# A change to a kernel

A Trainium2 kernel in raw Bass. Each change is traced through the code before it is run; then its result is given, and at the end why.

## The inputs

From the reference program:

~~~python
kernel_name = 'mk_conv_preact_d2_conv_nhwc64_85dc10'
_drawn_inputs = setup_inputs
def setup_inputs(seed: int = 0):
    np.random.seed(seed)
    _w = jnp.asarray
    def _rec_inputs():
        import jax
        import jax.numpy as jnp
        _gk = jax.random.key(seed)
        x = -0.000125 + 0.9999 * jax.random.normal(jax.random.fold_in(_gk, 1), (8, 256, 256, 64), jnp.float32)
        return x
    x = _rec_inputs()
    def _L0_conv_setup():
        import jax, jax.numpy as jnp
        import numpy as np
        MODES = 16
        DIMS = 2
        WIDTH = 64
        key = jax.random.key(seed)
        k1, k2, k3, k4 = jax.random.split(key, 4)
        scale = 1.0 / (np.sqrt(2.0) * WIDTH * WIDTH)
        bound = np.sqrt(1.0 / WIDTH)
        x = jax.random.normal(k1, (8, 256, 256, WIDTH), dtype=jnp.float32)
        conv = scale * jax.random.normal(k2, (2, MODES, MODES, WIDTH, WIDTH), dtype=jnp.float32)
        skip_kernel = jax.random.uniform(k3, (WIDTH, WIDTH), minval=-bound, maxval=bound, dtype=jnp.float32)
        skip_bias = jax.random.uniform(k4, (WIDTH,), minval=-bound, maxval=bound, dtype=jnp.float32)
        return {'x': x, 'conv': conv, 'skip_kernel': skip_kernel, 'skip_bias': skip_bias}
    _L0_conv_all = _L0_conv_setup()
    _L0_conv_in = {k: v for k, v in _L0_conv_all.items() if k in ('conv', 'skip_kernel', 'skip_bias', )}
    del _L0_conv_all
    def _L1_conv_setup():
        import jax, jax.numpy as jnp
        import numpy as np
        def _complex_matmul_2d(a, w):
            wr, wi = (w[..., 0], w[..., 1])
            ar, ai = (jnp.real(a), jnp.imag(a))
            out_r = jnp.einsum('bixy,ioxy->boxy', ar, wr) - jnp.einsum('bixy,ioxy->boxy', ai, wi)
            out_i = jnp.einsum('bixy,ioxy->boxy', ai, wr) + jnp.einsum('bixy,ioxy->boxy', ar, wi)
            return out_r + 1j * out_i
        key = jax.random.key(seed)
        ks = jax.random.split(key, 5)
        B, M, N, C, NM = (16, 256, 256, 64, 32)
        x = jax.random.normal(ks[0], (B, M, N, C), dtype=jnp.float32)
        fw_scale = 1.0 / (C * C) ** 0.5 * 0.5
        fw1 = jax.random.normal(ks[1], (C, C, NM, NM, 2), dtype=jnp.float32) * fw_scale
        fw2 = jax.random.normal(ks[2], (C, C, NM, NM, 2), dtype=jnp.float32) * fw_scale
        W = jax.random.normal(ks[3], (C, C), dtype=jnp.float32) * (1.0 / C ** 0.5)
        b = jnp.zeros((C,), dtype=jnp.float32)
        return {'x': x, 'fw1': fw1, 'fw2': fw2, 'W': W, 'b': b}
    _L1_conv_all = _L1_conv_setup()
    _L1_conv_in = {k: v for k, v in _L1_conv_all.items() if k in ('fw1', 'fw2', 'W', 'b', )}
    del _L1_conv_all
    return {
        "x": x,
        "L0_conv_conv": _L0_conv_in["conv"],
        "L0_conv_skip_kernel": _L0_conv_in["skip_kernel"],
        "L0_conv_skip_bias": _L0_conv_in["skip_bias"],
        "L1_conv_fw1": _L1_conv_in["fw1"],
        "L1_conv_fw2": _L1_conv_in["fw2"],
        "L1_conv_W": _L1_conv_in["W"],
        "L1_conv_b": _L1_conv_in["b"],
    }
def setup_inputs(seed=0):
    import zlib
    import numpy as np
    out = dict(_drawn_inputs(seed))
    spreads = {'L1_conv_b': (0.0, 0.1)}
    factors = {'L0_conv_conv': 200.0, 'L1_conv_fw1': 200.0, 'L1_conv_fw2': 200.0, 'L1_conv_W': 200.0}
    for name, (base, spread) in spreads.items():
        noise = np.random.default_rng([zlib.crc32(name.encode()), seed]).standard_normal(out[name].shape)
        drawn = base * np.exp(spread * noise) if base else spread * noise
        out[name] = jnp.asarray(drawn.astype(out[name].dtype))
    for name, factor in factors.items():
        out[name] = (out[name] * factor).astype(out[name].dtype)
    return out
~~~

## The kernel

This version passes the check below. Parts that the changes do not touch are left out, as marked.

~~~python
from contextlib import ExitStack
import numpy as np
import concourse.bass as bass
from concourse import mybir
F32 = mybir.dt.float32
F16 = mybir.dt.float16
ALU = mybir.AluOpType
ACT = mybir.ActivationFunctionType
AX = mybir.AxisListType
N = 256
C = 64
P = 128
# ... lines 13 to 20 left out
KC = 4
OH = C // 2
class Memory:
    def __init__(self, nc):
        self.nc, self.stack = nc, ExitStack()
    def sb(self, name, shape, dt=F32):
        return self.stack.enter_context(self.nc.sbuf_tensor(name, shape, dt))
    def ps(self, name, shape, dt=F32):
        return self.stack.enter_context(self.nc.psum_tensor(name, shape, dt))
# ... lines 30 to 35 left out
def load_constants(nc, pairs):
    with Memory(nc) as m:
        landed = m.sem("constants_landed")
        with nc.Block() as block:
            @block.sync
            def _(sp):
# ... lines 42 to 44 left out
def pass_1(nc, B, x, modes_x, gram, rows_dft, cols_dft, eye):
    with Memory(nc) as m:
        stage = [[m.sb(f"stage{s}_{i}", [P, CW, C]) for i in range(QUADS)] for s in range(2)]
        parts = [m.sb(f"parts{s}", [P, QUADS, CW, 2 * C], F16) for s in range(2)]
        rows = [m.sb(f"rows{i}", [P, C, P]) for i in range(2)]
        turned = m.sb("rows_turned", [P, P, C])
        modes = m.sb("modes", [P, K1 // 2, 2 * K1])
        row_ps = [m.ps(f"row_ps{i}", [P, ROW_W, C]) for i in range(2)]
        gram_ps = m.ps("gram_ps", [P, 512])
        turn_ps = [m.ps(f"turn_ps{i}", [P, TURN_C, P]) for i in range(2)]
        mode_ps = [m.ps(f"mode_ps{i}", [P, K1 // 4, 2 * K1]) for i in range(2)]
        landed = [[m.sem(f"stage_landed{s}_{i}") for i in range(QUADS)] for s in range(2)]
# ... lines 57 to 80 left out
        def _(sp):
            with sp.Fori(0, B) as b:
                for t in range(STEPS):
                    for i in range(QUADS):
                        hh, blk = divmod(i, 2)
                        sp.wait_ge(low, (b * STEPS + t) * QUADS + i + 1)
                        sp.dma_start(
                            stage[t % 2][i][:, :, :],
                            x[bass.ds(b, 1), hh * P:(hh + 1) * P, blk * P + t * CW:blk * P + (t + 1) * CW, :]
# ... lines 90 to 93 left out
        def _(act):
# ... lines 95 to 106 left out
            def take_turn(b, s):
# ... lines 108 to 111 left out
                nc.scalar.activation(turned[:, :, c:c + TURN_C], turn_ps[0][:, :, :].rearrange("p c n -> p n c"),
# ... lines 113 to 118 left out
            def store_modes(b, last):
                act.wait_ge(modes_taken, 2 * b + 4)
                for q in range(2):
                    dst = modes_x[b:b + 1] if last else modes_x[bass.ds(b, 1), :, :, :, :]
# ... lines 123 to 154 left out
        def _(dve):
# ... lines 156 to 163 left out
            def split(b, t, i):
                dve.wait_ge(high, (b * STEPS + t) * QUADS + i + 1)
                v = parts[t % 2]
                nc.vector.tensor_tensor(v[:, i, :, C:2 * C], stage[t % 2][i][:, :, :], v[:, i, :, 0:C],
                                        ALU.subtract).then_inc(low, 1)
# ... lines 169 to 175 left out
            def take_turn(b, s):
# ... lines 177 to 180 left out
                nc.vector.tensor_copy(turned[:, :, c:c + TURN_C],
                                      turn_ps[1][:, :, :].rearrange("p c n -> p n c")).then_inc(turn_taken[1], 1)
            def take_gram(b):
                dve.wait_ge(parts_used, (b + 1) * STEPS + 2)
                nc.vector.tensor_copy(gram[:, bass.ds(b, 1), :].rearrange("p o c -> p (o c)"),
                                      gram_ps[:, 0:2 * C]).then_inc(gram_taken, 1)
            def take_modes(b):
                dve.wait_ge(modes_ready, 2 * b + 3)
                dve.wait_ge(modes_stored, 32 * b + 1)
                nc.vector.tensor_scalar(modes[:, K1 // 4:, :], mode_ps[1][:, :, :], 1 / 256, None,
                                        ALU.mult).then_inc(modes_taken, 1)
# ... lines 192 to 218 left out
        def _(pe):
            def row_products(b, t, half):
                pe.wait_ge(rows_taken[half], b * STEPS + t + 1)
                v = parts[t % 2]
                n = 0
                for hh in range(HALVES):
                    if half == 0:
                        pe.wait_ge(low, (b * STEPS + t) * QUADS + 2 * (hh + 1) + 2 * QUADS)
                    for p, q in ((0, 0), (0, 1), (1, 0)):
                        for blk in range(2):
                            last = nc.tensor.matmul(
                                row_ps[half][blk * C:(blk + 1) * C, :, :], rows_dft[:, hh, q, :],
                                v[:, 2 * hh + blk, half * ROW_W:(half + 1) * ROW_W, p * C:(p + 1) * C],
# ... lines 232 to 234 left out
            def gram_products(b, t, half):
                if t == 0 and half == 0:
                    pe.wait_ge(gram_taken, b + 1)
                for w in range(half * ROW_W, (half + 1) * ROW_W):
                    for hh in range(HALVES):
                        first = (t, w, hh) == (0, 0, 0)
                        final = (t, w, hh) == (STEPS - 1, CW - 1, HALVES - 1)
                        for blk in range(2):
                            col = parts[t % 2][:, 2 * hh + blk, w, :]
                            last = nc.tensor.matmul(gram_ps[blk * C:(blk + 1) * C, 0:2 * C], col[:, 0:C], col,
                                                    start=first, stop=final)
                if half == 1:
# ... lines 247 to 257 left out
            def columns(b, s):
# ... lines 259 to 261 left out
                for kp in range(s * KP_STEP, (s + 1) * KP_STEP):
# ... lines 263 to 266 left out
                    for blk in range(2):
                        for ri in range(2):
                            at = blk * C + ri * K1 + 2 * kp
                            last = nc.tensor.matmul(mode_ps[i][:, j, :],
                                                    turned[:, at:at + 2, :].rearrange("p k c -> p (k c)"),
# ... lines 272 to 275 left out
            def image(b, parity, lag, last):
                for t in range(STEPS):
                    for half in range(2):
                        row_products(b, t, half)
                        gram_products(b, t, half)
                        s = 2 * t + half
# ... lines 282 to 295 left out
def norm_0(nc, B, gram, apply, modes_x, planes_d, x1_modes, fw, fw_first, w):
    MODES = K0 * K0
    MC = 64
    MB = 32
    XB = 8
    xm = x1_modes
    with Memory(nc) as m:
# ... lines 303 to 310 left out
        A = m.sb("A", [P, B, C])
# ... lines 312 to 320 left out
        xm_parts = [m.sb(f"xm_parts{i}", [C, 2, 512], F16) for i in range(2)]
        plane_parts = m.sb("plane_parts", [B * K0, 3, 2, K0, C], F16)
        zeros = m.sb("zeros", [B * (K1 - K0), (ROWS - COS_0) * C], F16)
        ps_products = m.ps("ps_products", [P, 512])
        ps_small = m.ps("ps_small", [P, 512])
        ps_mix = [m.ps(f"ps_mix{i}", [P, 512]) for i in range(2)]
        ps_apply = [m.ps(f"ps_apply{i}", [P, 512]) for i in range(2)]
        ps_plane = [m.ps(f"ps_plane{i}", [P, XB, C]) for i in range(2)]
# ... lines 329 to 343 left out
        apply_ready = m.sem("apply_ready")
# ... lines 345 to 355 left out
        zeroed = m.sem("plane_zeroed")
# ... lines 357 to 361 left out
        BANKS = MODES // MB
# ... lines 363 to 372 left out
        def _(sp):
# ... lines 374 to 386 left out
            for g in range(2):
                for first, row, plane in ((0, COS_0, g), (1, SIN_0, g + 1)):
                    sp.wait_ge(plane_split, 2 * (plane + 1))
                    for part in range(2):
                        sp.dma_start(planes_d[:, part, g, 0:K0, row:row + K0 - first, :].rearrange("b y k c -> b y (k c)"),
                                     plane_parts[:, plane, part, first:, :].rearrange("p k c -> p (k c)"),
                                     ).then_inc(planes_stored, 16)
            for i in range(2):
                sp.wait_ge(x1_ready[i], B // 2)
            sp.wait_ge(planes_stored, 16 * 8)
            sp.wait_ge(fw_landed, 32)
        @block.gpsimd
# ... lines 399 to 407 stand in the diff
                                   zeros[:, :]).then_inc(zeros_stored, 16)
            for t in range(6):
                pool.wait_ge(plane_taken, 2 * (t + 1))
                high, low = plane_slots(t)
                nc.gpsimd.tensor_tensor(low, planes[t % 2][:, :, :], high, ALU.subtract).then_inc(plane_split, 1)
            pool.wait_ge(zeros_stored, 16 * 4)
        @block.scalar
        def _(act):
            for b in range(B):
                act.dma_start(xm[C:, b, 0:K0, :, :], modes_x[b, :, 0:K0]).then_inc(modes_landed, 16)
            for n in range(2):
                act.wait_ge(var_ready, n + 1)
# ... lines 420 to 426 left out
                def high(t):
                    nc.scalar.activation(xm_parts[t % 2][:, 0, :], piece(t), ACT.Copy, scale=1 / 16).then_inc(xm_high, 1)
# ... lines 429 to 431 left out
                for t in range(PIECES):
                    act.wait_ge(U_ready, t + 1)
                    nc.scalar.activation(piece(t), ps_apply[t % 2][0:C, :], ACT.Copy).then_inc(U_taken, 1)
# ... lines 435 to 443 left out
        def _(dve):
            count = [0]
            def step(ins):
                count[0] += 1
                ins.then_inc(chain, 1)
                dve.wait_ge(chain, count[0])
            def norm(n, rows):
                dve.wait_ge(means_ready, n + 1)
                step(nc.vector.tensor_copy(means[0:rows, :, :].rearrange("p s b -> p (s b)"), ps_small[0:rows, 0:2 * B]))
                step(nc.vector.tensor_tensor(var[0:rows, :], means[0:rows, 0, :], means[0:rows, 0, :], ALU.mult))
                step(nc.vector.tensor_tensor(var[0:rows, :], means[0:rows, 1, :], var[0:rows, :], ALU.subtract))
                nc.vector.tensor_scalar(var[0:rows, :], var[0:rows, :], 0.0, EPS, ALU.max, ALU.add).then_inc(var_ready, 1)
                dve.wait_ge(std_ready, n + 1)
                step(nc.vector.reciprocal(rstd[0:rows, :], std[0:rows, :]))
                step(nc.vector.tensor_tensor(std[0:rows, :], rstd[0:rows, :], rstd[0:rows, :], ALU.mult))
                step(nc.vector.tensor_tensor(std[0:rows, :], std[0:rows, :], var[0:rows, :], ALU.mult))
                step(nc.vector.tensor_scalar(std[0:rows, :], std[0:rows, :], -0.5, 1.5, ALU.mult, ALU.add))
                step(nc.vector.tensor_tensor(rstd[0:rows, :], rstd[0:rows, :], std[0:rows, :], ALU.mult))
                nc.vector.scalar_tensor_tensor(out=shift[0:rows, :], in0=means[0:rows, 0, :], scalar=-1.0,
                                               in1=rstd[0:rows, :], op0=ALU.mult, op1=ALU.mult).then_inc(shift_ready, 1)
                dve.wait_ge(shift_ready, n + 1)
            dve.wait_ge(products_ready, 1)
            step(nc.vector.tensor_copy(products[:, :, :].rearrange("p b c -> p (b c)"), ps_products[:, 0:B * C]))
            for b in range(B):
                ins = nc.vector.tensor_tensor(scratch[:, b, :], products[:, b, :], w["eye_twice"][:, :], ALU.mult)
            step(ins)
            step(nc.vector.tensor_reduce(sums[:, 1, :], scratch[:, :, :], AX.X, ALU.add))
            step(nc.vector.tensor_scalar(sums[:, 1, :], sums[:, 1, :], 1 / N / N, None, ALU.mult))
            dve.wait_ge(modes_landed, 32 * B)
            nc.vector.tensor_scalar(sums[:, 0, :], xm[:, :, 0, 0, 0], 1 / N, None, ALU.mult).then_inc(sums_ready, 1)
            norm(0, P)
            for b in range(B):
                ins = nc.vector.scalar_tensor_tensor(out=A[:, b, :], in0=w["skip"][:, :], scalar=rstd[:, b:b + 1],
                                                     in1=w["eye_twice"][:, :], op0=ALU.mult, op1=ALU.add)
            ins.then_inc(A_ready, 1)
            for b in range(B):
                for d in range(2):
                    rows = slice(d * C, (d + 1) * C)
                    for r in range(2):
                        src = xm[rows, b, 0:K0, r if d == 0 else 1 - r, 0:K0]
                        dst = mixed_in[rows, :, r, b].rearrange("p (x y) -> p x y", x=K0)
                        nc.vector.tensor_scalar(dst, src, rstd[rows, b:b + 1], -1.0 if (d, r) == (1, 0) else 1.0,
                                                ALU.mult, ALU.mult)
            dve.wait_ge(const_ready, 1)
            step(nc.vector.tensor_scalar(const[:, :], ps_small[0:C, 64:64 + B], w["skip_bias"][:, 0:1], float(N),
                                         ALU.add, ALU.mult))
            for d in range(2):
                rows = slice(d * C, (d + 1) * C)
                ins = nc.vector.scalar_tensor_tensor(out=mixed_in[rows, 0, d, :], in0=shift[rows, :], scalar=float(N),
# ... lines 493 to 506 stand in the diff
            for t in range(BANKS):
                for n in pieces_of(t):
                    dve.wait_ge(xm_high, n + 1)
                    v = xm_parts[n % 2]
                    nc.vector.scalar_tensor_tensor(out=v[:, 1, :], in0=piece(n), scalar=1 / 16, in1=v[:, 0, :],
                                                   op0=ALU.mult, op1=ALU.subtract).then_inc(xm_split, 1)
                dve.wait_ge(mix_ready, t + 1)
                for odd in range(2):
                    v = ps_mix[t % 2][odd * C:(odd + 1) * C, 0:MB * B].rearrange("p (k r b) -> p k r b", r=2, b=B)
                    for r in range(2):
                        for x0 in range(MB // K0):
                            modes = v[:, x0 * K0 // 2:(x0 + 1) * K0 // 2, r, :].rearrange("p k b -> p b k")
                            nc.vector.tensor_copy(S[:, r, t * MB // K0 + x0, :, odd::2], modes)
                            ins = nc.vector.tensor_scalar(S_weighted[:, r, t * MB // K0 + x0, :, odd::2], modes, 2.0, None,
                                                          ALU.mult)
                ins.then_inc(mix_taken, 1)
            dve.wait_ge(mix_taken, BANKS)
            step(nc.vector.tensor_tensor(S[:, 0, 0, :, 0], S[:, 0, 0, :, 0], const[:, :], ALU.add))
# ... lines 525 to 527 left out
            step(nc.vector.tensor_copy(S_weighted[:, :, :, :, 0], S[:, :, :, :, 0]))
            step(nc.vector.tensor_scalar(flat(S_real), flat(S_weighted), 0.5, None, ALU.mult))
            nc.vector.tensor_copy(S_real[:, 0, 0, :, 0], S[:, 0, 0, :, 0])
            step(nc.vector.memset(S_real[:, 1, 0, :, 0], 0.0))
            dve.wait_ge(U_taken, 4 * B)
            for b in range(B):
                for r in range(2):
                    ins = nc.vector.tensor_tensor(xm[0:C, b, 0:K0, r, 0:K0], xm[0:C, b, 0:K0, r, 0:K0],
                                                  S_real[:, r, :, b, :], ALU.add)
            step(ins)
            for b in range(B):
                for r in range(2):
                    ins = nc.vector.scalar_tensor_tensor(out=S_real[:, r, :, b, :], in0=xm[0:C, b, 0:K0, r, 0:K0],
                                                         scalar=2.0, in1=S_real[:, r, :, b, :], op0=ALU.mult,
                                                         op1=ALU.subtract)
            step(ins)
            step(nc.vector.tensor_tensor(flat(S_real), flat(S_real), flat(S_weighted), ALU.mult))
            step(nc.vector.tensor_reduce(cross_sum[:, :], S_real[:, :, :, :, :].rearrange("p r x b y -> p b (r x) y"),
                                         AX.XY, ALU.add))
            dve.wait_ge(square_ready, 1)
            step(nc.vector.tensor_tensor(cross_sum[:, :], cross_sum[:, :], ps_small[0:C, 128:128 + B], ALU.add))
            nc.vector.tensor_scalar(sums[0:C, 0, :], xm[0:C, :, 0, 0, 0], 1 / N, None, ALU.mult).then_inc(sums_ready, 1)
            nc.vector.tensor_scalar(sums[0:C, 1, :], cross_sum[:, :], 1 / N / N, None, ALU.mult).then_inc(sums_ready, 1)
            norm(1, C)
            nc.vector.scalar_tensor_tensor(out=xm[0:C, :, 0, 0, 0], in0=means[0:C, 0, :], scalar=float(-N),
                                           in1=xm[0:C, :, 0, 0, 0], op0=ALU.mult, op1=ALU.add).then_inc(centered, 1)
            dve.wait_ge(centered, 1)
            for b in range(0, B, 2):
                v = xm[0:C, b, :, :, :].rearrange("p x r y -> p (x r y)")
                nc.vector.tensor_scalar(v, v, rstd[0:C, b:b + 1], None, ALU.mult).then_inc(x1_ready[0], 1)
        @block.tensor
        def _(pe):
# ... lines 560 to 562 left out
            last.then_inc(products_ready, 1)
            pe.wait_ge(sums_ready, 1)
            nc.tensor.matmul(ps_small[:, 0:2 * B], w["pair_mean"][:, :], sums[:, :, :].rearrange("p s b -> p (s b)"),
                             start=True, stop=True).then_inc(means_ready, 1)
            pe.wait_ge(shift_ready, 1)
            nc.tensor.matmul(ps_small[0:C, 64:64 + B], w["skip"][0:C, :], shift[0:C, :],
                             start=True, stop=True).then_inc(const_ready, 1)
            pe.wait_ge(A_ready, 1)
            for b in range(B):
                last = nc.tensor.matmul(ps_products[0:C, b * C:(b + 1) * C], products[0:C, b, :], A[0:C, b, :],
                                        start=True, stop=True)
            last.then_inc(GA_ready, 1)
# ... lines 575 to 586 stand in the diff
            for t in range(BANKS):
                k = t * MB // MC
                if t * MB % MC == 0:
                    pe.wait_ge(weights_landed[k % 2], 32 * (k // 2 + 1))
                if t >= 2:
                    pe.wait_ge(mix_taken, t - 1)
                for j in range(MB):
                    mode = t * MB + j
                    last = nc.tensor.matmul(ps_mix[t % 2][j % 2 * C:(j % 2 + 1) * C, j // 2 * 2 * B:(j // 2 + 1) * 2 * B],
                                            weights[k % 2][:, mode % MC, :],
                                            mixed_in[:, mode, :, :].rearrange("p r b -> p (r b)"),
                                            start=True, stop=True)
# ... lines 599 to 623 left out
def mixing_1(nc, B, x1_modes, fw, fw_first, mixed):
    SL = 2
    MG = K1 // 4
# ... lines 627 to 629 left out
    BANKS = 4
    TURN = 8
    with Memory(nc) as m:
# ... lines 633 to 636 left out
        ps = [m.ps(f"mix_ps{i}", [P, MG, 2 * OH]) for i in range(BANKS)]
        landed = [m.sem(f"fw_landed{i}") for i in range(SL)]
        zeroed = m.sem("zeroed")
# ... lines 640 to 657 left out
        def _(sp):
# ... lines 659 to 676 left out
        def _(act):
# ... lines 678 to 695 left out
        def _(pool):
# ... lines 697 to 701 left out
            for i in range(KC):
                nc.gpsimd.memset(blocks[i][0:C, 1, :, :, :], 0.0).then_inc(zeroed, 1)
                place(i)
            nc.gpsimd.memset(zeros[:, :], 0.0).then_inc(zeroed, 1)
            pool.wait_ge(zeroed, KC + 1)
# ... lines 707 to 714 left out
        def _(pe):
            with pe.Fori(0, K1 // TURN) as t:
                for i in range(TURN // KC):
                    for part in range(PASSES):
                        n = i * PASSES + part
                        pe.wait_ge(landed[n % SL], 32 * (t * (TURN // KC * PASSES // SL) + n // SL + 1))
                        for k in range(KC):
                            step = n * KC + k
                            if part == 0:
                                pe.wait_ge(placed_0, t * TURN + i * KC + k + 1)
                                pe.wait_ge(placed_1, t * TURN + i * KC + k + 1)
                                if step < KC:
                                    pe.wait_ge(zeroed, k + 1)
                                    pe.wait_ge(zeroed_1, k + 1)
                            pe.wait_ge(taken, t * (TURN * PASSES) + step + 1)
                            for g in range(MG):
                                for j in range(4):
                                    y = MG * j + g
                                    last = nc.tensor.matmul(
                                        ps[step % BANKS][32 * j:32 * j + R, g, :],
# ... lines 735 to 738 left out
        def quadrants():
            return [slice(32 * j, 32 * j + R) for j in range(4)] if R < 32 else [slice(0, P)]
        @block.vector
        def _(dve):
# ... lines 743 to 752 left out
            for chunk in range(CHUNKS_1):
# ... lines 754 to 757 left out
                for part in range(PASSES):
                    for k in range(KC):
                        step = part * KC + k
                        dve.wait_ge(ready, chunk * CHUNK_STEPS + step + 1)
                        for rows in quadrants():
                            last = nc.vector.tensor_copy(out[i][rows, :, k, part * 2 * OH:(part + 1) * 2 * OH],
                                                         ps[step % BANKS][rows, :, :])
# ... lines 765 to 771 left out
S1 = slice(2, P, 4)
C1_AGAIN = slice(3, P, 4)
C0 = slice(0, P, 8)
S0 = slice(1, P - 8, 8)
C1_FIRST = P - 7
def spread(j, n):
    return slice(j, j + 8 * (n - 1) + 1, 8)
PARTS_IN = 8
def relay_part(nc, D, by_channel, n):
    part = slice(n * C // PARTS_IN, (n + 1) * C // PARTS_IN)
    v = by_channel[:, part, :]
# ... lines 783 to 789 left out
def project_1(nc, B, mixed, planes_d, w, D, by_channel, planes_landed, planes_turned):
    Q = K1 // 4 + 1
    STEP = 3
# ... lines 793 to 796 left out
    with Memory(nc) as m:
# ... lines 798 to 800 left out
        turned = [m.sb(f"turned{i}", [P, STEP, P]) for i in range(2)]
        out = [m.sb(f"project_out{i}", [P, 2, 2, 2, Q, C], F16) for i in range(2)]
        ps_turn = [m.ps(f"ps_turn{i}", [P, STEP, P]) for i in range(2)]
        ps_out = [m.ps(f"ps_out{i}", [P, STEP, 2, C]) for i in range(4)]
# ... lines 805 to 843 left out
        def _(sp):
# ... lines 845 to 854 left out
        def _(pool):
            for b in range(B):
# ... lines 857 to 861 left out
                if 2 <= b < 2 + PARTS_IN // 2:
                    for n in range(2 * (b - 2), 2 * (b - 1)):
                        relay_part(nc, D, by_channel, n).then_inc(planes_turned, 1)
# ... lines 865 to 867 left out
        def _(dve):
            def combine(b):
# ... lines 870 to 873 left out
                for f in range(2):
                    nc.vector.tensor_tensor(T[f][:, :, 0, :], v[:, f, 0, :, :, 0], v[:, f, 1, :, :, 1],
                                            ALU.subtract).then_inc(combined, 1)
                    nc.vector.tensor_tensor(T[f][:, :, 1, :], v[:, f, 0, :, :, 1], v[:, f, 1, :, :, 0],
                                            ALU.add).then_inc(combined, 1)
            def add_up(b):
# ... lines 880 to 882 left out
                for h, op in enumerate((ALU.add, ALU.subtract)):
# ... lines 884 to 892 left out
            for b in range(B):
                for s in range(STEPS):
# ... lines 895 to 897 left out
                    for g in range(2):
                        last = nc.vector.scalar_tensor_tensor(out=low[:, g], in0=ps_out[n % 4][:, :, g, :],
                                                              scalar=PROJECT_SCALE, in1=high[:, g], op0=ALU.mult,
                                                              op1=ALU.subtract)
# ... lines 902 to 907 left out
        def _(pe):
# ... lines 909 to 920 left out
            for n in range(B * STEPS):
# ... lines 922 to 926 left out
                for j in range(STEP):
                    h = (n % STEPS * STEP + j) // Q
                    first = n % STEPS == 0 and j == 0
                    last = nc.tensor.matmul(ps_out[n % 4][:, j, :, :].rearrange("p a c -> p (a c)"),
                                            turned[n % 2][:, j, :], w["project"][:, h, :], start=True, stop=not first)
# ... lines 932 to 936 left out
        def _(act):
            def take_turn(n):
# ... lines 939 to 941 left out
                nc.scalar.activation(turned[n % 2][:, :, :], ps_turn[n % 2][:, :, :], ACT.Copy).then_inc(turn_taken, 1)
# ... lines 943 to 960 left out
WB = 128
BLOCKS = N // WB
COPIES = 7
W2 = 32
UW = 8
UNITS = W2 // UW
CHUNKS = HALVES * N // W2
U = CHUNKS * UNITS
UB = U // BLOCKS
X_SLOTS = 4
Y_SLOTS = 4
GC = 4
GROUPS_2 = C // GC
LAST_TABLES = ("eye", "waves_w", "waves_h1", "waves_h0")
TURN_GROUPS = 2
PARTS_2 = GROUPS_2 // TURN_GROUPS
TILE_SHAPE = [P, WB // UW, C, UW]
def pass_2(nc, B, x, y, apply, planes, w, D, by_channel, planes_landed, planes_turned):
    with Memory(nc) as m:
        high_tile = [m.sb(f"high_tile{t}", TILE_SHAPE, F16) for t in range(BLOCKS)]
        low_tile = [m.sb(f"low_tile{t}", TILE_SHAPE, F16) for t in range(BLOCKS)]
        tile_0 = [m.sb(f"tile_0{t}", TILE_SHAPE, F16) for t in range(BLOCKS)]
        x_in = [m.sb(f"x_in{i}", [P, W2, C]) for i in range(X_SLOTS)]
# ... lines 984 to 993 stand in the diff
        col_taken = m.sem("col_taken")
        tiles_filled = m.sem("tiles_filled")
        x_landed = [m.sem(f"x_landed{i}") for i in range(X_SLOTS)]
        turn_ready = m.sem("x_turn_ready")
        turn_high = m.sem("x_turn_high")
        turn_split = m.sem("x_turn_split")
        wave_ready = m.sem("wave_ready")
        relu_ready = m.sem("relu_ready")
        y_ready = m.sem("y_ready")
        y_done = m.sem("y_done")
        y_stored = [m.sem(f"y_stored{i}") for i in range(Y_SLOTS)]
        block = m.stack.enter_context(nc.Block())
        def chunk_at(ch):
            return ch // HALVES, ch % HALVES
# ... lines 1008 to 1010 left out
        def group_number(b, t, g):
            return (b * BLOCKS + t) * GROUPS_2 + g
        @block.sync
        def _(sp):
            def load(b, ch):
                wq, hh = chunk_at(ch)
                sp.wait_ge(turn_ready, (b * CHUNKS + ch + 1) * UNITS)
                sp.dma_start(x_in[ch % X_SLOTS][:, :, :],
                             x[bass.ds(b, 1), hh * P:(hh + 1) * P, wq * W2:(wq + 1) * W2, :]
                             .rearrange("o h w c -> h (o w) c")).then_inc(x_landed[ch % X_SLOTS], 16)
            def load_planes(b):
                v = planes[bass.ds(b, 1)].rearrange("o q g y k c -> (o q g y) k c")
                sp.wait_ge(planes_turned, PARTS_2 * b)
                sp.dma_start(D[:, :, :], v).then_inc(planes_landed, 16)
            def fill_tiles(b, t):
                sp.wait_ge(col_taken, group_number(b, t, GROUPS_2 - 1) + 3)
                high, low, zero = high_tile[t], low_tile[t], tile_0[t]
                for dst, src in ((low[C1_AGAIN], high[S1]),
                                 (zero[spread(0, K0)], high[C0]), (zero[spread(1, K0 - 1)], high[S0]),
                                 (zero[spread(2, K0)], low[C0]), (zero[spread(3, K0 - 1)], low[S0]),
                                 (zero[spread(4, K0 - 1)], high[spread(8, K0 - 1)]), (zero[spread(5, K0 - 1)], high[S0])):
                    sp.dma_start(dst, src).then_inc(tiles_filled, 16)
            def image(b, last):
                for ch in range(CHUNKS):
                    wq, hh = chunk_at(ch)
                    sp.wait_ge(y_done, b * U + (ch + 1) * UNITS + 2)
                    sp.dma_start(y[bass.ds(b, 1), hh * P:(hh + 1) * P, wq * W2:(wq + 1) * W2, :]
                                 .rearrange("o h w c -> h (o w) c"),
                                 y_out[ch % Y_SLOTS][:, :, :]).then_inc(y_stored[ch % Y_SLOTS], 16)
                    if ch + X_SLOTS < CHUNKS:
                        load(b, ch + X_SLOTS)
                    elif not last:
                        load(b + 1, ch + X_SLOTS - CHUNKS)
                    if (ch + 1) * UNITS == GROUPS_2:
# ... lines 1045 to 1047 left out
                    if (ch + 1) * UNITS == UB + GROUPS_2 and not last:
                        fill_tiles(b + 1, 0)
            for i in range(Y_SLOTS):
                sp.sem_inc(y_stored[i], 1)
            for n in range(X_SLOTS):
                load(0, n)
            sp.wait_ge(tiles_cleared, BLOCKS)
            fill_tiles(0, 0)
            for b in range(B):
                image(b, b == B - 1)
            for i in range(Y_SLOTS):
                sp.wait_ge(y_stored[i], 16 * B * CHUNKS // Y_SLOTS + 1)
# ... lines 1060 to 1066 stand in the diff
                nc.gpsimd.memset(tile_0[t][:, :, :, :], 0.0).then_inc(tiles_cleared, 1)
            for b in range(1, B):
                pool.wait_ge(planes_landed, 16 * (b + 1))
                pool.wait_ge(col_ready, group_number(b - 1, BLOCKS - 1, GROUPS_2 - 1) + 1)
                for n in range(PARTS_2):
                    relay_part(nc, D, by_channel, n).then_inc(planes_turned, 1)
        @block.scalar
        def _(act):
            def columns(b, t, g):
                act.wait_ge(col_ready, group_number(b, t, g) + 1)
                nc.scalar.activation(columns_of(high_tile[t], g), column_bank(g), ACT.Copy, scale=1 / 16).then_inc(col_high, 1)
            def split(b, u):
                act.wait_ge(turn_ready, b * U + u + 1 + X_SLOTS * UNITS)
                act.wait_ge(y_ready, b * U + u + 1)
                nc.scalar.activation(turned[u % 2][:, 0, :, :], ps_turn[u % 2][:, :, :], ACT.Copy).then_inc(turn_high, 1)
            def image(b, last):
                for u in range(U):
                    if u + 1 < U:
                        split(b, u + 1)
                    elif not last:
# ... lines 1087 to 1093 stand in the diff
                        if not ahead:
                            columns(b, t, g)
                        elif not last:
                            columns(b + 1, t, g)
            act.sem_inc(relu_ready, 2)
            for g in range(GROUPS_2):
                columns(0, 0, g)
            split(0, 0)
            for b in range(B):
                image(b, b == B - 1)
        @block.vector
        def _(dve):
            dve.sem_inc(col_taken, 2)
            dve.sem_inc(turn_split, 2)
            dve.sem_inc(y_done, 2)
            def columns(b, t, g):
                dve.wait_ge(col_high, group_number(b, t, g) + 1)
                nc.vector.scalar_tensor_tensor(out=columns_of(low_tile[t], g), in0=column_bank(g),
                                               scalar=1 / 16, in1=columns_of(high_tile[t], g),
                                               op0=ALU.mult, op1=ALU.subtract).then_inc(col_taken, 1)
            def split(b, u):
                dve.wait_ge(turn_high, b * U + u + 1)
                v = turned[u % 2]
                nc.vector.tensor_tensor(v[:, 1, :, :], ps_turn[u % 2][:, :, :], v[:, 0, :, :],
                                        ALU.subtract).then_inc(turn_split, 1)
            def image(b, last):
                for u in range(U):
                    if u + 1 < U:
                        split(b, u + 1)
                    elif not last:
                        split(b + 1, 0)
                    ch, j = divmod(u, UNITS)
                    if group_of(u):
                        ahead, t, g = group_of(u)
                        if not ahead:
                            columns(b, t, g)
                        elif not last:
                            columns(b + 1, t, g)
                    if j == 0:
# ... lines 1133 to 1142 stand in the diff
            for b in range(B):
                image(b, b == B - 1)
        @block.tensor
        def _(pe):
            pe.sem_inc(turn_ready, X_SLOTS * UNITS)
            pe.sem_inc(y_ready, 2)
            def turn(b, u):
                ch, j = divmod(u, UNITS)
                if j == 0:
                    pe.wait_ge(x_landed[ch % X_SLOTS], 16 * (b * (CHUNKS // X_SLOTS) + ch // X_SLOTS + 1))
                pe.wait_ge(turn_split, b * U + u + 1)
                for k in range(UW // 2):
                    at = j * UW + 2 * k
                    last = nc.tensor.transpose(ps_turn[u % 2][:, k, :], x_in[ch % X_SLOTS][:, at:at + 2, :]
# ... lines 1157 to 1168 stand in the diff
                for u in range(U):
                    ch, j = divmod(u, UNITS)
                    wq, hh = chunk_at(ch)
                    t = u // UB
                    w0 = wq * W2 + j * UW - t * WB
                    high, low, zero = (v[t][:, w0 // UW, :, :] for v in (high_tile, low_tile, tile_0))
                    if u + 1 < U:
                        turn(b, u + 1)
                    elif not last:
# ... lines 1178 to 1190 stand in the diff
                            columns(b, tt, g)
                        elif not last:
                            columns(b + 1, tt, g)
# ... lines 1194 to 1203 stand in the diff
            turn(0, 0)
            for b in range(B):
                image(b, b == B - 1)
def dft_constants():
    def parts(a):
        hi = a.astype(np.float16)
        return np.stack([hi, (a - hi).astype(np.float16)], -2)
    def angle(n, k):
        return 2 * np.pi * ((n[:, None] * k[None, :]) % N) / N
    t = {}
    n = np.arange(N)
    a = angle(n, np.arange(K1))
# ... lines 1216 to 1233 left out
    t["waves_h1"] = e
# ... lines 1235 to 1239 left out
    t["waves_h0"] = e
# ... lines 1241 to 1250 left out
def prepare(nc, w):
    with Memory(nc) as m:
        done = m.sem("prepared")
        block = m.stack.enter_context(nc.Block())
        @block.vector
        def _(dve):
            project, re, im = w["project"], slice(0, C), slice(C, 2 * C)
            nc.vector.memset(project[:, :, :], 0.0).then_inc(done, 1)
            nc.vector.tensor_scalar(w["bias_n"][:, :], w["bias"][:, :], N / PROJECT_SCALE, None, ALU.mult).then_inc(done, 1)
            dve.wait_ge(done, 2)
            for h, rows, cols in ((0, re, re), (0, im, im), (1, im, re)):
                nc.vector.tensor_tensor(project[rows, h, cols], w["W"][rows, :], w["eye"][rows, rows],
                                        ALU.add).then_inc(done, 1)
            dve.wait_ge(done, 5)
            nc.vector.tensor_scalar(project[re, 1, im], project[re, 0, re], -1.0, None, ALU.mult).then_inc(done, 1)
def two_fourier_layers(nc, x, conv, skip_kernel, skip_bias, fw1, fw2, W, bias, y, tables):
    B = x.shape[0]
    scratch = {}
    for name, shape, dt in (("modes_x", (B, C, K1, 2, K1), F32), ("planes", (B, 2, 2, K1, ROWS, C), F16),
# ... lines 1270 to 1276 stand in the diff
        early = m.stack.enter_context(ExitStack())
        first = early.enter_context(Memory(nc))
        for name, t in tables.items():
            if name not in LAST_TABLES:
                w[name] = first.sb(f"c_{name}", list(t.shape), t.dtype)
        loads = [(w[name][:], tables[name]) for name in tables]
        for name, shape in (("skip", [P, C]), ("skip_bias", [C, 1])):
            w[name] = first.sb(f"w_{name}", shape)
        for d in range(2):
            loads.append((w["skip"][d * C:(d + 1) * C, :], skip_kernel))
            loads.append((w["W"][d * C:(d + 1) * C, :], W))
        loads.append((w["skip_bias"][:, :], skip_bias.unsqueeze(1)))
        loads.append((w["bias"][:, :], bias.unsqueeze(0)))
# ... lines 1290 to 1294 left out
        with Memory(nc) as mm:
            x1_modes = mm.sb("x1_modes", [P, B, K1, 2, K1])
            fw_first = mm.sb("fw_first", [P, OH, KC, 2 * K1])
            norm_0(nc, B, gram, apply, scratch["modes_x"], scratch["planes"], x1_modes, (fw1, fw2), fw_first, w)
            mixing_1(nc, B, x1_modes, (fw1, fw2), fw_first, scratch["mixed"])
        early.close()
        relayed = (m.sb("planes_in", [P, ROWS, C], F16), m.sb("by_channel", [P, C, P], F16),
                   m.sem("planes_landed"), m.sem("planes_turned"))
        project_1(nc, B, scratch["mixed"], scratch["planes"], w, *relayed)
        pass_2(nc, B, x, y, apply, scratch["planes"], w, *relayed)
# ... lines 1305 to 1320 left out
~~~

## The check

Each version is built for the chip and then run in the instruction-level simulator with its race detector on. The run must end, and the outputs must be finite and agree with the reference within bounds. A version can fail by a data race, a semaphore race, a deadlock, NaN or inf, wrong values, a read of memory that it has not written, or a refusal by the build. The simulator fills memory that was never written with NaN and refuses most reads of bytes that still belong to an earlier tile. The race detector takes semaphore waits and drains, with what follows from them, as order. Queue order serves between TensorE's matmuls and transposes, except in the row-tile case below; on another engine it does not order a compute instruction's write after an earlier compute instruction's read, whatever the distance. It also counts as data races, when nothing orders them, two engines on one PSUM bank and 32-partition quadrant, reads included; two matmuls from different row tiles of one tiling mode into one bank and quadrant; and two Pool instructions in which different Q7 cores both read or both write the same 16 partitions, the cores being counted from each operand's start partition. A wait on an engine's compute instruction covers its earlier compute instructions. Most reads of SBUF or PSUM bytes last written under another tensor's name are refused, padding included.

## Change 1, to the kernel above

~~~diff
--- before.py
+++ after.py
@@ -399,9 +399,6 @@
         def _(pool):
             nc.gpsimd.memset(zeros[:, :], 0.0).then_inc(zeroed, 1)
             pool.wait_ge(zeroed, 1)
-            for d, other in ((slice(0, C), 1), (slice(C, P), 0)):
-                nc.gpsimd.memset(apply[d, :, :, :, other], 0.0).then_inc(zeroed, 1)
-            pool.wait_ge(zeroed, 3)
             for part in range(2):
                 for g in range(2):
                     pool.dma_start(planes_d[:, part, g, K0:K1, COS_0:ROWS, :].rearrange("b y k c -> b y (k c)"),
@@ -493,14 +490,9 @@
                                                      in1=mixed_in[rows, 0, d, :], op0=ALU.mult, op1=ALU.add)
                 step(ins)
             dve.sem_inc(input_ready, 1)
-            halves = [slice(0, C), slice(C, P)]
-            for j, d in enumerate(halves):
-                ins = nc.vector.tensor_scalar(apply[d, :, 0, :, j], A[d, :, :], 16.0, None, ALU.mult)
-            step(ins)
-            for j, d in enumerate(halves):
-                nc.vector.scalar_tensor_tensor(out=apply[d, :, 1, :, j], in0=A[d, :, :], scalar=16.0,
-                                               in1=apply[d, :, 0, :, j], op0=ALU.mult,
-                                               op1=ALU.subtract).then_inc(apply_ready, 1)
+            step(nc.vector.tensor_scalar(apply[:, :, 0, :], A[:, :, :], 16.0, None, ALU.mult))
+            nc.vector.scalar_tensor_tensor(out=apply[:, :, 1, :], in0=A[:, :, :], scalar=16.0, in1=apply[:, :, 0, :],
+                                           op0=ALU.mult, op1=ALU.subtract).then_inc(apply_ready, 1)
             dve.wait_ge(GA_ready, 1)
             nc.vector.tensor_tensor(scratch[0:C, :, :].rearrange("p b c -> p (b c)"), ps_products[0:C, 0:B * C],
                                     A[0:C, :, :].rearrange("p b c -> p (b c)"), ALU.mult).then_inc(AGA_ready, 1)
@@ -575,12 +567,12 @@
             def apply_to_modes(t):
                 b = t // 4
                 if t == 0:
-                    pe.wait_ge(apply_ready, 2)
+                    pe.wait_ge(apply_ready, 1)
                 if t >= 2:
                     pe.wait_ge(U_taken, t - 1)
                 pe.wait_ge(xm_split, t + 1)
                 for n, (p, q) in enumerate(((0, 0), (0, 1), (1, 0))):
-                    last = nc.tensor.matmul(ps_apply[t % 2][0:C, :], apply[0:C, b, q, :, 0], xm_parts[t % 2][:, p, :],
+                    last = nc.tensor.matmul(ps_apply[t % 2][0:C, :], apply[0:C, b, q, :], xm_parts[t % 2][:, p, :],
                                             start=(n == 0), stop=(n == 2))
                 last.then_inc(U_ready, 1)
             pe.wait_ge(input_ready, 1)
@@ -984,10 +976,10 @@
         turned = [m.sb(f"x_turned{i}", [P, 2, UW // 2, P], F16) for i in range(2)]
         relu = [m.sb(f"relu{i}", [P, UW, C]) for i in range(2)]
         y_out = [m.sb(f"y_out{i}", [P, W2, C]) for i in range(Y_SLOTS)]
-        ps_col = [m.ps(f"ps_col{i}", [P, WB // UW, GC, UW]) for i in range(2)]
+        ps_col = m.ps("ps_col", [P, WB // UW, GC, UW])
         ps_turn = [m.ps(f"ps_xt{i}", [P, UW // 2, P]) for i in range(2)]
-        ps_y = [m.ps(f"ps_y{i}", [P, C, UW]) for i in range(2)]
-        ps_wave = [m.ps(f"ps_wave{i}", [P, C, UW]) for i in range(2)]
+        ps_y = [[m.ps(f"ps_y{i}_{e}", [P, 512]) for e in range(2)] for i in range(2)]
+        ps_wave = m.ps("ps_wave", [P, C, UW])
         tiles_cleared = m.sem("tiles_cleared")
         col_ready = m.sem("col_ready")
         col_high = m.sem("col_high")
@@ -1060,7 +1052,9 @@
         def columns_of(v, g):
             return v[:, :, g * GC:(g + 1) * GC, :].rearrange("p k c w -> p k (c w)")
         def column_bank(g):
-            return ps_col[g % 2][:, :, :, :].rearrange("p k c w -> p k (c w)")
+            return ps_col[:, :, :, :].rearrange("p k c w -> p k (c w)")
+        def y_bank(u, e):
+            return ps_y[u % 2][e][:, 0:UW // 2 * C].rearrange("p (k c) -> p k c", c=C)
         @block.gpsimd
         def _(pool):
             for t in range(BLOCKS):
@@ -1087,7 +1081,7 @@
                         split(b + 1, 0)
                     act.wait_ge(wave_ready, b * U + u + 1)
                     act.wait_ge(y_done, b * U + u + 1)
-                    nc.scalar.activation(relu[u % 2][:, :, :], ps_wave[u % 2][:, :, :].rearrange("p c w -> p w c"), ACT.Relu,
+                    nc.scalar.activation(relu[u % 2][:, :, :], ps_wave[:, :, :].rearrange("p c w -> p w c"), ACT.Relu,
                                          scale=1 / 16).then_inc(relu_ready, 1)
                     if group_of(u):
                         ahead, t, g = group_of(u)
@@ -1133,10 +1127,11 @@
                         dve.wait_ge(y_stored[ch % Y_SLOTS], b * (16 * CHUNKS // Y_SLOTS) + 16 * (ch // Y_SLOTS) + 1)
                     dve.wait_ge(relu_ready, b * U + u + 3)
                     dve.wait_ge(y_ready, b * U + u + 3)
-                    nc.vector.scalar_tensor_tensor(out=y_out[ch % Y_SLOTS][:, j * UW:(j + 1) * UW, :],
-                                                   in0=ps_y[u % 2][:, :, :].rearrange("p c w -> p w c"), scalar=1 / 16,
-                                                   in1=relu[u % 2][:, :, :],
-                                                   op0=ALU.mult, op1=ALU.add).then_inc(y_done, 1)
+                    for e in range(2):
+                        last = nc.vector.scalar_tensor_tensor(out=y_out[ch % Y_SLOTS][:, j * UW + e:(j + 1) * UW:2, :],
+                                                              in0=y_bank(u, e), scalar=1 / 16,
+                                                              in1=relu[u % 2][:, e::2, :], op0=ALU.mult, op1=ALU.add)
+                    last.then_inc(y_done, 1)
             for g in range(GROUPS_2):
                 columns(0, 0, g)
             split(0, 0)
@@ -1157,12 +1152,12 @@
                                                .rearrange("p w c -> p (w c)"), w["eye"][:, :])
                 last.then_inc(turn_ready, 1)
             def columns(b, t, g):
-                pe.wait_ge(col_taken, group_number(b, t, g) + 1)
+                pe.wait_ge(col_taken, group_number(b, t, g) + 2)
                 if t == 0 and g % TURN_GROUPS == 0:
                     pe.wait_ge(planes_turned, PARTS_2 * b + g // TURN_GROUPS + 1)
                 for c in range(GC):
                     for q in range(2):
-                        last = nc.tensor.matmul(ps_col[g % 2][:, :, c, :], by_channel[:, g * GC + c, :],
+                        last = nc.tensor.matmul(ps_col[:, :, c, :], by_channel[:, g * GC + c, :],
                                                 w["waves_w"][:, q, t * WB:(t + 1) * WB], start=(q == 0), stop=(q == 1))
                 last.then_inc(col_ready, 1)
             def image(b, last):
@@ -1178,13 +1173,15 @@
                         turn(b + 1, 0)
                     if u % UB == 0:
                         pe.wait_ge(tiles_filled, 16 * COPIES * (b * BLOCKS + t + 1))
-                    pe.wait_ge(relu_ready, b * U + u + 1)
+                    pe.wait_ge(relu_ready, b * U + u + 2)
                     for q, v in enumerate((high, low)):
-                        mm = nc.tensor.matmul(ps_wave[u % 2][:, :, :], w["waves_h1"][:, hh, q, :], v,
+                        mm = nc.tensor.matmul(ps_wave[:, :, :], w["waves_h1"][:, hh, q, :], v,
                                               start=(q == 0), stop=(q == 1))
                     mm.then_inc(wave_ready, 1)
                     pe.wait_ge(y_done, b * U + u + 1)
-                    nc.tensor.matmul(ps_y[u % 2][:, :, :], w["waves_h0"][:, hh, :], zero, start=True, stop=False)
+                    for e in range(2):
+                        nc.tensor.matmul(y_bank(u, e).rearrange("p k c -> p c k"), w["waves_h0"][:, hh, :],
+                                         zero[:, :, e::2], start=True, stop=False)
                     if group_of(u):
                         ahead, tt, g = group_of(u)
                         if not ahead:
@@ -1194,10 +1191,11 @@
                     pe.wait_ge(turn_split, b * U + u + 3)
                     for k in range(UW // 2):
                         for n, (p, q) in enumerate(((0, 0), (0, 1), (1, 0))):
-                            mm = nc.tensor.matmul(
-                                ps_y[u % 2][:, :, 2 * k:2 * k + 2], turned[u % 2][:, p, k, :],
-                                apply[:, bass.ds(b, 1), q, :, :].rearrange("p o c w -> p (o c) w"),
-                                start=False, stop=(n == 2 and k == UW // 2 - 1))
+                            for e in range(2):
+                                half = slice(e * C, (e + 1) * C)
+                                mm = nc.tensor.matmul(y_bank(u, e)[:, k, :], turned[u % 2][half, p, k, :],
+                                                      apply[half, b, q, :], start=False,
+                                                      stop=(n == 2 and k == UW // 2 - 1))
                     mm.then_inc(y_ready, 1)
             for g in range(GROUPS_2):
                 columns(0, 0, g)
@@ -1270,7 +1268,7 @@
                             ("mixed", (2, B, 2, K1 // 8 + 1, K1, 8, 2 * C), F32)):
         scratch[name] = nc.dram_tensor(name, shape, dt, kind="Internal").ap()
     with Memory(nc) as m:
-        apply = m.sb("apply", [P, B, 2, C, 2], F16)
+        apply = m.sb("apply", [P, B, 2, C], F16)
         w = {name: m.sb(f"c_{name}", list(tables[name].shape), tables[name].dtype) for name in LAST_TABLES}
         for name, shape in (("W", [P, C]), ("project", [P, 2, 2 * C]), ("bias", [1, C]), ("bias_n", [1, C])):
             w[name] = m.sb(f"w_{name}", shape)
~~~

### Trace

1. Hunks in order.
 - norm_0 Pool: two memsets of `apply` and the wait `zeroed` 3 go.
 - norm_0 DVE: `apply` is filled by one instruction per part; `apply_ready` gets 1 instead of 2.
 - norm_0 PE: waits `apply_ready` 1 and reads `apply[0:C, b, q, :]`.
 - pass_2 tiles: `ps_col` and `ps_wave` become one bank each, `ps_y` becomes two slots of two banks.
 - helpers: `column_bank` and the new `y_bank`.
 - ACT: relu reads the one `ps_wave`.
 - DVE: two interleaved writes to `y_out`, one increment.
 - PE columns: waits `col_taken` +2.
 - PE image: waits `relu_ready` +2; two wave-zero matmuls; 64-row matmuls by half.
 - `apply` shape becomes [P, B, 2, C].

2. `apply` coverage. Do the lost memsets leave unwritten bytes? They zeroed the off-diagonal half `other`, an index that no longer exists. `apply[:, :, 0, :]` and `apply[:, :, 1, :]` cover all of [128, 8, 2, 64]. `A` has both halves written by `out=A[:, b, :]` over 128 partitions, from `skip`, loaded at both `d`, and `eye_twice`. So partitions 64..127 should hold the same matrix as 0..63, as the old code needed too. DVE reads `A` after several `step` waits, which cover its earlier writes. `step` also orders part 0 before the subtraction that reads it. All shapes are [128, 8, 64]. Nothing is unwritten.

3. Semaphores of norm_0. `apply_ready` rises to 1 with the last instruction, and `pe.wait_ge(apply_ready, 1)` covers part 0 as well. `zeroed` reaches 1; the printed Pool lines wait for 1. Another waiter could sit in the omitted lines, but none is visible. PE in norm_0 reads the contiguous [64, 64] stationary slice against [64, 512] moving, giving `ps_apply[0:C]`; that is legal. pass_2 reads `apply` after this block has ended.

4. PSUM space. `ps_col` 16*4*8 = 512 fp32, one bank. `ps_turn` takes 2, `ps_y` 4 and `ps_wave` 64*8 = 512, one bank. The sum is 8 banks, exactly the eight there are. `apply` shrinks from 4096 to 2048 bytes per partition, so SBUF is easier.

5. Single `ps_col`. `dve.sem_inc(col_taken, 2)` first. Group 0 waits for 2 and passes; group 1 waits for 3, meaning DVE has finished group 0. DVE reads only after `col_high`, so ACT's read is finished too. Group 15 waits 17, satisfied by groups 0..14. Thus PE never overlaps either reader in that bank, and ACT's and DVE's reads are ordered by `col_high`. `fill_tiles` waits group 15 + 3 = 18, all sixteen.

6. Does the tighter wait close a cycle? `group_of` is left out, but the fill points at 16 and 48 units indicate one group per unit in stretches of sixteen. PE at unit u issues group n after the relu wait for u-1, and needs DVE's group n-1. ACT does `columns` for n-1 after relu u-1; its `col_ready` came from PE's unit u-1. DVE reaches it after `split(u)`, which needs `turn_ready` for u, issued by PE in unit u-1, and after y of u-2, whose matmuls PE issued in unit u-2. None needs something behind PE's wait. The prologue is a plain chain: PE g, ACT g, DVE g, PE g+1. No cycle appears.

7. Single `ps_wave`. `act.sem_inc(relu_ready, 2)`: unit 0 waits 2; unit 1 waits 3, relu 0 complete; unit 63 of image 0 waits 65, relu 0..62. Unit 0 of image 1 waits 66, relu 63 included. ACT reads u only after `wave_ready` u+1. For relu u-1 ACT first needs `split(u)`, with `turn_ready` from PE's unit u-1 and `y_ready` ≥ u+1, that is y through u-2. PE issued both before the wait. `y_done` ≥ u needs unit u-3, also behind. It does not block.

8. `ps_y` and `relu` slots. PE waits `y_done` ≥ u+1; with the initial 2 this means u-1 finished units, the last being u-2, which used the same u%2. DVE's increment sits on e=1, and a wait on it covers e=0's earlier read. ACT's overwrite of `relu[u % 2]` uses the same count. The stores wait `y_done` too, so both strided writes are covered.

9. Layout. `y_bank(u, e)` is [128, 4, 64], 256 fp32 at the start of its bank. The wave matmul writes it as (c, k) with moving `zero[:, :, e::2]`, [128, 64, 4], w = 2k+e. The transpose turns `x_in[:, at:at+2, :]` into partitions w*64+c, so half e is pixel 2k+e. It accumulates to `y_bank[:, k, :]`, the same pixel. DVE sends k to `j * UW + e` step 2: e=1, j=0 gives 1, 3, 5, 7; j=3 gives 25, 27, 29, 31. `relu[:, e::2, :]` picks the same pixels. `in0` is the only PSUM operand, and the output and `in1` start at partition 0. Values match: the removed zero blocks contributed nothing.

10. Accumulation bits. Each bank gets its own `start=True` matmul, clearing the bank's bits and setting those of all 256 columns on four quadrants. The later `start=False` matmuls therefore add. Two groups are never opened in one bank: e selects different tensors.

11. Row tiles. Is there a clash between K=64 matmuls at rows 0 and 64? The loop alternates e, and each writes its own bank: `ps_y[u % 2][0]` only from rows 0..63, `[1]` only from rows 64..127. So two row tiles of one mode never meet in a bank and quadrant. Both operands begin at the same partition, 0 or 64, a legal tile row. The opening matmul in each bank uses all 128 rows, a different tiling mode occupying the whole array; the stated conflict is between row tiles of one mode, and queue order remains between these. The next full matmul into the bank stands behind `y_done`.

12. Completion. `mm.then_inc(y_ready, 1)` hangs on the last e=1 matmul, while DVE first reads bank e=0, whose last matmul ran in the other row tile. The Trainium skill's TensorE page says concurrent matmuls complete in program order and one increment on the last tile is sound; the check also lets a wait cover the engine's earlier instructions. This closes the read of bank 0.

13. Weighing. Counts, layouts and banks agree throughout. The riskiest new access is the pair of 64-row accumulations onto a 128-row opening matmul, closed by `y_bank(u, e)` giving each row tile its own bank and by `y_ready` on the last matmul. A small doubt stays over how the detector treats full against half row tiles, and over omitted waiters on `zeroed` and `apply_ready`. The forecast is a pass.

Verdict before the run: it passes the check (chance of passing: 87 in 100).

### Result

The version deadlocked.

~~~text
DeadlockException: Deadlock detected!
simulate(): machine quiescent with 44 timeline(s) still parked — deadlock:
  core 0 I-10214: parked on SemWait { wait: SyncWait { sync_type: semaphore, id: 187, ant_name: Some("col_ready"), wait_mode: sem_ge_imm, wait_value: Some(34), wait_reg: None }, receive_overhead_ns: 8 }
  core 0 I-13806: parked on SemWait { wait: SyncWait { sync_type: semaphore, id: 200, ant_name: Some("y_ready"), wait_mode: sem_ge_imm, wait_value: Some(36), wait_reg: None }, receive_overhead_ns: 7 }
  core 0 I-18529: parked on SemWait { wait: SyncWait { sync_type: semaphore, id: 189, ant_name: Some("col_taken"), wait_mode: sem_ge_imm, wait_value: Some(35), wait_reg: None }, receive_overhead_ns: 29 }
[cut]
~~~

## Trying a fix

In the cut message, `col_ready` 34 is ACT's wait for group 33, `col_taken` 35 is PE's wait before group 33, and `y_ready` 36 is DVE's wait for unit 33. Prologue and image 0's second block give `col_taken` 2 + 32 = 34; group 32, `columns(b + 1, 0, 0)`, must supply 35. Yet DVE sits at unit 33's output: it skipped the groups ahead. The change's `last = nc.vector.scalar_tensor_tensor(...)` rebinds the parameter `last` of DVE's `image(b, last)`. From unit 1 an instruction stands there, so `elif not last` is likely false while the program is built, dropping those groups and `split(b + 1, 0)`. The output instruction needs another name. PE's `image` already uses `mm`; `last` in `turn` and `columns` is local to them.

~~~diff
--- before.py
+++ after.py
@@ -1129,8 +1129,8 @@
                     dve.wait_ge(y_ready, b * U + u + 3)
                     for e in range(2):
-                        last = nc.vector.scalar_tensor_tensor(out=y_out[ch % Y_SLOTS][:, j * UW + e:(j + 1) * UW:2, :],
+                        ins = nc.vector.scalar_tensor_tensor(out=y_out[ch % Y_SLOTS][:, j * UW + e:(j + 1) * UW:2, :],
                                                               in0=y_bank(u, e), scalar=1 / 16,
                                                               in1=relu[u % 2][:, e::2, :], op0=ALU.mult, op1=ALU.add)
-                    last.then_inc(y_done, 1)
+                    ins.then_inc(y_done, 1)
             for g in range(GROUPS_2):
                 columns(0, 0, g)
~~~

With `last` again only the image flag, DVE builds group 32 and its successors plus the next image's first split, so `col_taken` reaches 35 and ACT, DVE and PE advance. No count, bank or space changes. The remaining risk is a second fault in parts that the deadlock hid: the rest of image 0, later images, and the values of `y`. The traced waits and separate banks speak for a pass. Chance of passing: 90 in 100.

The patched version passed the check.

The run confirms that the rename removes the deadlock and that nothing behind it fails the check; the patched version was not run on a chip. The patch cures the fault: DVE again emits the groups ahead and the next image's first split. It adds no wait and gives up no part of the change or any overlap. The printed code shows no other place to mend. That groups ahead fall by unit 33 rests on the left-out `group_of`.

## Why change 1 failed

A Python parameter keeps its value in a function only until a statement there assigns its name, and `elif not last:` is decided while the program is emitted. An instruction object counts as true. The rule is Python name binding, together with the semaphore counts in the code.

Before the change the output was one call with `.then_inc(y_done, 1)` attached and no name, so the flag stayed intact. The missing increments are absent from the program itself, so by the code a chip would wait for ever too (not run).

The trace in hindsight. Step 6 went wrong. It asked whether the tighter wait closes a cycle and answered "No cycle appears", assuming that DVE emits `columns` for every group, the next image's included. It weighed order between engines but never evaluated `elif not last:` after the first trip of DVE's loop. Step 9 followed the new `y_out` write for pixels and step 8 for its increment; neither looked at the name it is assigned to.

The printed code was enough: `def image(b, last)` encloses the assignment, and `elif not last:` is tested in later trips for both `split` and `columns`. Step 7's count for image 1 is right by the wait values, though the failing version never reaches unit 0 there. Step 13's "Counts, layouts and banks agree throughout" is false for `col_taken`: in the run it gets no increment after that of group 31. The bank, layout and shape counts in steps 4, 9 and 10 stand, and the patched version passed with them unchanged.

To carry over. When a change stores an instruction in a new local name inside a function that emits a loop, check that the name is not a parameter or flag tested in a later trip. Then count the increments actually emitted after the loop's first trip.
